# A change to a kernel

A Trainium2 kernel in Tile. Each change is traced through the code before it is run; then its result is given, and at the end why.

## The inputs

From the reference program:

~~~python
kernel_name = 'mk_prb_d1_jaxref_r4_2f3741'
_drawn_inputs = setup_inputs
def setup_inputs(seed: int=0):
    np.random.seed(seed)
    _w = jnp.asarray
    def _L0_attn_setup():
        import jax, jax.numpy as jnp
        import numpy as np
        B, N, C, H = (8, 1024, 256, 16)
        D = C // H
        EPS = 1e-12
        def _l2norm(x):
            n = jnp.sqrt(jnp.sum(x * x, axis=-1, keepdims=True))
            return x / jnp.maximum(n, EPS)
        key = jax.random.key(seed)
        ks = jax.random.split(key, 5)
        return {'x': jax.random.normal(ks[0], (B, N, C), dtype=jnp.float32), 'qkv_w': jax.random.normal(ks[1], (C, 3 * C), dtype=jnp.float32) * 0.02, 'qkv_b': jax.random.normal(ks[2], (3 * C,), dtype=jnp.float32) * 0.02, 'proj_w': jax.random.normal(ks[3], (C, C), dtype=jnp.float32) * 0.02, 'proj_b': jax.random.normal(ks[4], (C,), dtype=jnp.float32) * 0.02}
    _L0_attn_in = _L0_attn_setup()
    def _L0_ffn_setup():
        import jax, jax.numpy as jnp
        import numpy as np
        HIDDEN = 256
        INTER = 1024
        key = jax.random.key(seed)
        k1, k2, k3, k4, k5 = jax.random.split(key, 5)
        hidden_states = jax.random.normal(k1, (4, 512, HIDDEN), dtype=jnp.float32)
        W1 = jax.random.normal(k2, (HIDDEN, INTER), dtype=jnp.float32) * (1.0 / np.sqrt(HIDDEN))
        b1 = jax.random.normal(k3, (INTER,), dtype=jnp.float32) * 0.02
        W2 = jax.random.normal(k4, (INTER, HIDDEN), dtype=jnp.float32) * (1.0 / np.sqrt(INTER))
        b2 = jax.random.normal(k5, (HIDDEN,), dtype=jnp.float32) * 0.02
        return {'hidden_states': hidden_states, 'W1': W1, 'b1': b1, 'W2': W2, 'b2': b2}
    _L0_ffn_in = _L0_ffn_setup()
    _d = {'L0_attn_x': _L0_attn_in['x'], 'L0_attn_qkv_w': _L0_attn_in['qkv_w'], 'L0_attn_qkv_b': _L0_attn_in['qkv_b'], 'L0_attn_proj_w': _L0_attn_in['proj_w'], 'L0_attn_proj_b': _L0_attn_in['proj_b'], 'L0_ffn_W1': _L0_ffn_in['W1'], 'L0_ffn_b1': _L0_ffn_in['b1'], 'L0_ffn_W2': _L0_ffn_in['W2'], 'L0_ffn_b2': _L0_ffn_in['b2']}
    _x0 = _d['L0_attn_x']
    _d['L0_attn_x'] = jax.random.normal(jax.random.fold_in(jax.random.key(seed), 1), (8, 1024, 256), dtype=_x0.dtype)
    del _x0
    return _d
def setup_inputs(seed=0):
    import zlib
    import numpy as np
    out = dict(_drawn_inputs(seed))
    spreads = {}
    factors = {'L0_attn_proj_b': 6.418, 'L0_ffn_b1': 8.0, 'L0_ffn_b2': 6.418}
    for name, (base, spread) in spreads.items():
        noise = np.random.default_rng([zlib.crc32(name.encode()), seed]).standard_normal(out[name].shape)
        drawn = base * np.exp(spread * noise) if base else spread * noise
        out[name] = jnp.asarray(drawn.astype(out[name].dtype))
    for name, factor in factors.items():
        out[name] = (out[name] * factor).astype(out[name].dtype)
    return out
~~~

## The kernel

This version passes the check below.

~~~python
from contextlib import ExitStack
import concourse.bass as bass
import concourse.tile as tile
from concourse import mybir
from concourse.bass import ts
from concourse.masks import make_identity
from concourse._compat import with_exitstack
F32 = mybir.dt.float32
AF = mybir.ActivationFunctionType
ALU = mybir.AluOpType
AX = mybir.AxisListType
@with_exitstack
def kernel_body(
    ctx: ExitStack,
    tc: tile.TileContext,
    x: bass.AP,
    qkv_w: bass.AP,
    qkv_b: bass.AP,
    proj_w: bass.AP,
    proj_b: bass.AP,
    w1: bass.AP,
    b1: bass.AP,
    w2: bass.AP,
    b2: bass.AP,
    out: bass.AP,
):
    nc = tc.nc
    P = 128
    B, N, C = x.shape
    H, D = 16, 16
    assert H * D == C
    INTER = w1.shape[1]
    NT = N // P
    HT = NT // 2
    HN = N // 2
    KC = C // P
    FC = INTER // P
    G = P // D
    S = 32
    R = P // S
    NP, HP = NT // 2, HT // 2
    WARM = 15
    LN_EPS = 1e-5
    L2_EPS = 1e-12
    const = ctx.enter_context(tc.tile_pool(name="const", bufs=1))
    big = ctx.enter_context(tc.tile_pool(name="big", bufs=2))
    one = ctx.enter_context(tc.tile_pool(name="one", bufs=1))
    work = ctx.enter_context(tc.tile_pool(name="work", bufs=2))
    small = ctx.enter_context(tc.tile_pool(name="small", bufs=2))
    psum = ctx.enter_context(tc.tile_pool(name="psum", bufs=7, space=bass.MemoryType.PSUM))
    ps_mix = ctx.enter_context(tc.tile_pool(name="ps_mix", bufs=1, space=bass.MemoryType.PSUM))
    CJ = C // R
    def rows_v(v, b, n):
        return v[b].rearrange("(n p t) c -> n p t c", n=2, p=P)[n]
    def squares_v(v, b, n, j):
        return v[b].rearrange("(n s r t) (j c) -> n j s r t c", n=2, s=S, r=R, j=R)[n, j]
    def bank(shape, name):
        return psum.tile(shape, F32, tag="bank", name=name)
    xs, xqs, xns, xnTs, xSs, hTs, qks, qTs, mixes, Ms, hSs = ({} for _ in range(11))
    def load(b, cuts=(0, HT, NT)):
        if b not in xs:
            xs[b] = xns[b] = one.tile([P, NT, C], F32, tag=f"x{b % 2}", name=f"x_{b}")
        for i, j in zip(cuts, cuts[1:]):
            n = i // HT
            nc.sync.dma_start(
                out=xs[b][:, i:j, :],
                in_=rows_v(x, min(b, B - 1), n)[:, i - n * HT : j - n * HT, :],
            )
    def load_squares(b, halves=(0, 1)):
        xqs[b] = one.tile([P, 2, R, HT, CJ], F32, tag="xq", name=f"xq_{b}")
        for n in halves:
            for j in range(R):
                nc.sync.dma_start(out=xqs[b][ts(j, S), n], in_=squares_v(x, b, n, j))
    ctx.enter_context(tc.manual_schedule())
    wqkv_sb = const.tile([P, KC, 3 * C], F32, tag="wqkv", name="wqkv_sb")
    qkvb_sb = const.tile([P, 3 * C], F32, tag="qkvb", name="qkvb_sb")
    def load_wqkv(cols, queue=nc.sync):
        for k in range(KC):
            queue.dma_start(out=wqkv_sb[:, k, cols], in_=qkv_w[ts(k, P), cols])
    def load_qkvb(cols):
        nc.sync.dma_start(out=qkvb_sb[:, cols], in_=qkv_b[cols].partition_broadcast(P))
    of_qk, of_v = slice(0, 2 * C), slice(2 * C, 3 * C)
    load(0, (0, 1, 2, 4))
    load_qkvb(of_qk)
    load(0, (4, 6, 8))
    b1_rows = one.tile([FC, P], F32, tag="gT", name="b1_rows")
    nc.sync.dma_start(out=b1_rows, in_=b1.rearrange("(k p) -> k p", p=P))
    w1_sb = const.tile([P, KC, INTER], F32, tag="w1", name="w1_sb")
    for k in range(KC):
        nc.sync.dma_start(out=w1_sb[:, k, :], in_=w1[ts(k, P), :])
    load_wqkv(of_v)
    load_qkvb(of_v)
    projw_sb = const.tile([P, KC, C], F32, tag="projw", name="projw_sb")
    w2_sb = const.tile([P, FC, C], F32, tag="w2", name="w2_sb")
    ob = const.tile([P, 3, 2], F32, tag="ob", name="ob")
    def load_halves(dst, w):
        src = w.rearrange("(k p) (j m c) -> m j p k c", p=P, m=2, c=S)
        for m in range(2):
            for j in range(R):
                nc.sync.dma_start(out=dst[:, :, (m * R + j) * S : (m * R + j + 1) * S], in_=src[m, j])
    def load_rest():
        load_halves(projw_sb, proj_w)
        load_halves(w2_sb, w2)
        for i, v in enumerate((proj_b, b2)):
            for j in range(R):
                nc.sync.dma_start(
                    out=ob[ts(j, S), i, :],
                    in_=v.rearrange("(j m c) -> j c m", m=2, c=S)[j],
                )
    mean = one.tile([P, P], F32, tag="Mt", name="mean")
    nc.vector.memset(mean, 1.0 / P)
    ident = const.tile([P, P], F32, tag="ident", name="ident")
    make_identity(nc, ident)
    eps_sb = const.tile([P, 1], F32, tag="eps", name="eps_sb")
    nc.vector.memset(eps_sb, LN_EPS)
    root = const.tile([P, 1], F32, tag="root", name="root")
    nc.scalar.activation(root, eps_sb, AF.Sqrt)
    load_wqkv(of_qk, nc.scalar)
    ones = const.tile([P, 1], F32, tag="ones", name="ones")
    nc.vector.memset(ones, 1.0)
    blk = const.tile([P, G], F32, tag="blk", name="blk")
    nc.vector.tensor_reduce(blk, ident.rearrange("p (g d) -> p g d", d=D), AX.X, ALU.add)
    def sums_of_b(eng, blocks, t):
        b11, b12, b21, b22 = blocks
        for dst, p, q in (
            (t[0], b12, b11), (t[1], b22, t[0]), (b12, b22, b12), (t[2], b21, t[1]),
        ):
            eng.tensor_tensor(dst, p, q, ALU.subtract)
    def sums_of_a(eng, blocks, s1, s2, s4, s3=True):
        a11, a12, a21, a22 = blocks
        eng.tensor_tensor(s1, a21, a22, ALU.add)
        eng.tensor_tensor(s2, s1, a11, ALU.subtract)
        eng.tensor_tensor(s4, a12, s2, ALU.subtract)
        if s3:
            eng.tensor_tensor(a21, a11, a21, ALU.subtract)
    HM, FH, HC = INTER // 2, FC // 2, C // 2
    w1t = const.tile([P, 3, HM], F32, tag="w1t", name="w1t")
    w2t = const.tile([P, 3, FH, HC], F32, tag="w2t", name="w2t")
    def sums_of_w1():
        sums_of_b(
            nc.gpsimd, [w1_sb[:, k, ts(m, HM)] for k in range(2) for m in range(2)],
            [w1t[:, i, :] for i in range(3)],
        )
    def sums_of_w2():
        sums_of_b(
            nc.gpsimd, [w2_sb[:, ts(k, FH), ts(m, HC)] for k in range(2) for m in range(2)],
            [w2t[:, i, :, :] for i in range(3)],
        )
        nc.gpsimd.tensor_tensor(ob[:, 2, :], ob[:, 0, :], ob[:, 1, :], ALU.add)
    def halves(tt):
        return [tt[:, k, ts(n, HP), :, :] for n in range(2) for k in range(2)]
    def sums_of_x(b, part):
        a11, a12, a21, a22 = halves(xnTs[b])
        if part == 0:
            xSs[b] = [
                one.tile([P, HP, P, 2], F32, tag=f"xS{i}", name=f"xS{i}_{b}") for i in (1, 2)
            ]
            s1, s2 = xSs[b]
            nc.gpsimd.tensor_tensor(s1, a21, a22, ALU.add)
            nc.gpsimd.tensor_tensor(s2, s1, a11, ALU.subtract)
            if b > 0:
                s3_of_x(b)
        else:
            s4 = one.tile([P, HP, P, 2], F32, tag="xS4", name=f"xS4_{b}")
            nc.gpsimd.tensor_tensor(s4, a12, xSs[b][1], ALU.subtract)
            xSs[b].append(s4)
    def s3_of_x(b):
        a11, a12, a21, a22 = halves(xnTs[b])
        nc.gpsimd.tensor_tensor(a21, a11, a21, ALU.subtract)
    stats = {}
    def norm_stats(b, tiles):
        for _ in norm_stats_steps(b, tiles):
            pass
    def norm_stats_steps(b, tiles):
        xt, n = xs[b], len(tiles)
        st = work.tile([P, NT, 6], F32, tag="st", name=f"st_{b}_{tiles[0]}")[:, :n, :]
        mv = small.tile([P, NT, 2], F32, tag="mv", name=f"mv_{b}_{tiles[0]}")[:, :n, :]
        for i, t in enumerate(tiles):
            nc.vector.bn_stats(st[:, i, :], xt[:, t, :])
            yield
        for i in range(n):
            nc.vector.bn_aggr(mv[:, i, :], st[:, i, :])
        rstd = small.tile([P, NT], F32, tag="rstd", name=f"rstd_{b}_{tiles[0]}")[:, :n]
        nc.scalar.activation(rstd, mv[:, :, 1], AF.Sqrt, bias=eps_sb)
        for i, t in enumerate(tiles):
            stats[b, t] = i, mv, rstd
        yield
    def norm_scale(b, tiles, on_act):
        i, mv, rstd = stats[b, tiles[0]]
        nc.vector.reciprocal(rstd, rstd)
        if on_act:
            nmr = small.tile([P, NT], F32, tag="nmr", name=f"nmr_{b}_{i}")[:, : len(tiles)]
            nc.vector.scalar_tensor_tensor(nmr, mv[:, :, 0], -1.0, rstd, ALU.mult, ALU.mult)
            for t in tiles:
                stats[b, t] += (nmr,)
    def norm_apply(b, tiles):
        for t in tiles:
            xt, xn = xs[b][:, t, :], xns[b][:, t, :]
            i, mv, rstd, *nmr = stats.pop((b, t))
            if nmr:
                nc.scalar.activation(
                    xn, xt, AF.Identity, bias=nmr[0][:, i : i + 1], scale=rstd[:, i : i + 1]
                )
            else:
                nc.vector.tensor_scalar(
                    xn, xt, mv[:, i, 0:1], rstd[:, i : i + 1], ALU.subtract, ALU.mult
                )
    def turn_on_pe(dst, src, name, halves=(0, 1), copies=(nc.scalar.copy, nc.scalar.copy)):
        for h in halves:
            for kc in range(KC):
                tp = bank([P, HT, P], f"tp{name}_{h}_{kc}")
                for i in range(HT):
                    nc.tensor.transpose(tp[:, i, :], src[:, h * HT + i, ts(kc, P)], ident)
                copies[kc](
                    dst[:, kc, ts(h, HP), :, :].rearrange("p u m w -> p u w m"),
                    tp.rearrange("p (u w) m -> p u w m", w=2),
                )
    def turn(dst, src, name):
        sq = one.tile([P, R, KC, NP, S, 2], F32, tag="turn", name=f"turn_{name}")
        src = src[:, :, 0:C].rearrange("p (u w) (k j s) -> p j k u w s", w=2, k=KC, s=S)
        for j in range(R):
            nc.vector.transpose(sq[:, j, :, :, :, :].rearrange("p k u s w -> p k u w s"), src[:, j])
            for r in range(R):
                nc.sync.dma_start(
                    out=dst[ts(j, S), :, :, ts(r, S), :], in_=sq[ts(r, S), j, :, :, :, :]
                )
            yield
    turns = {}
    def turn_x(b):
        if b not in xnTs:
            xnTs[b] = big.tile([P, KC, NP, P, 2], F32, tag="xnT", name=f"xnT_{b}")
            turns["x", b] = turn(xnTs[b], xns[b], f"x_{b}")
        next(turns["x", b])
    def project(b, within={}, behind={}, held_to=0):
        xnT = xnTs[b]
        if b not in qks:
            qks[b] = one.tile([P, NT, 2 * C], F32, tag="qk", name=f"qk_{b}")
        qk = qks[b]
        late, held = [], []
        for h in range(2):
            ss = small.tile([P, HT, 2 * H], F32, tag="ssk" if h else "ssq", name=f"ss_{b}_{h}", bufs=1)
            for s in range(2):
                norms_of[b, h, s] = ss[:, :, ts(s, H)]
            for i in range(HT):
                t = h * HT + i
                pq = bank([P, 512], f"pq_{b}_{t}")
                for kc in range(KC):
                    nc.tensor.matmul(
                        pq, xnT[:, kc, t // 2, :, t % 2], wqkv_sb[:, kc, 0 : 2 * C],
                        start=(kc == 0), stop=(kc == KC - 1), skip_group_check=True,
                    )
                    if kc == 0:
                        within.get(t, lambda: None)()
                nc.vector.tensor_tensor(qk[:, t, :], pq, qkvb_sb[:, 0 : 2 * C], ALU.add)
                def square(t=t, ss=ss, i=i):
                    sq = work.tile([P, 2 * C], F32, tag="yt", name=f"sq_{b}_{t}")
                    nc.scalar.activation(sq, qk[:, t, :], AF.Square)
                    return lambda: nc.vector.tensor_reduce(
                        ss[:, i, :], sq.rearrange("p (g d) -> p g d", d=D), AX.X, ALU.add
                    )
                held.append(square)
                while held and t >= held_to:
                    late.append(held.pop(0)())
                    while len(late) > 1:
                        late.pop(0)()
                behind.get(t, lambda: None)()
        while late:
            late.pop(0)()
    norms_of = {}
    def invert(ss):
        nc.vector.tensor_scalar_max(ss, ss, L2_EPS * L2_EPS)
        nc.scalar.activation(ss, ss, AF.Sqrt)
        nc.vector.reciprocal(ss, ss)
    def norms_of_first(s):
        parts = [norms_of[0, h, s] for h in range(2)]
        for p in parts:
            nc.vector.tensor_scalar_max(p, p, L2_EPS * L2_EPS)
        yield
        for p in parts:
            nc.scalar.activation(p, p, AF.Sqrt)
        yield
        for p in parts:
            nc.vector.reciprocal(p, p)
        yield
    wt = const.tile([P, 3, C], F32, tag="wt", name="wt")
    dbias = const.tile([P, C], F32, tag="dbias", name="dbias")
    def sums_of_wqk():
        nc.gpsimd.tensor_tensor(dbias, qkvb_sb[:, 0:C], qkvb_sb[:, C : 2 * C], ALU.subtract)
        sums_of_b(
            nc.gpsimd, [wqkv_sb[:, k, ts(m, C)] for k in range(2) for m in range(2)],
            [wt[:, i, :] for i in range(3)],
        )
    def part_of_qk(b, n, g, m):
        return qks[b][:, n * HT + 2 * g : n * HT + 2 * g + 2, ts(m, C)]
    def squares_of(b, n, g, m, ss):
        sq = work.tile([P, 2, C], F32, tag="yt", name=f"sq_{b}_{n}_{g}_{m}")
        nc.scalar.activation(sq, part_of_qk(b, n, g, m), AF.Square)
        return lambda: nc.vector.tensor_reduce(
            ss[:, n * HT + 2 * g : n * HT + 2 * g + 2, :],
            sq.rearrange("p w (g d) -> p w g d", d=D), AX.X, ALU.add,
        )
    def project_by_sums(b):
        xnT, xS = xnTs[b], xSs[b]
        qks[b] = one.tile([P, NT, 2 * C], F32, tag="qk", name=f"qk_{b}")
        ss = small.tile([P, NT, H], F32, tag="ssk", name=f"ssk_{b}", bufs=1)
        a11, a12, s3, a22 = halves(xnT)
        s1, s2, s4 = xS
        b11, t3, b21, b22 = (wqkv_sb[:, k, ts(m, C)] for k in range(2) for m in range(2))
        t1, t2, t4 = (wt[:, i, :] for i in range(3))
        bq, bk = (
            qkvb_sb[:, ts(m, C)].unsqueeze(1).to_broadcast([P, 2, C]) for m in range(2)
        )
        def mm(dst, a, rhs, g, start, stop):
            for w in range(2):
                nc.tensor.matmul(
                    dst[:, w, :], a[:, g, :, w], rhs, start=start and w == 0, stop=stop,
                    skip_group_check=True,
                )
        def add(dst, p, q):
            nc.vector.tensor_tensor(dst, p, q, ALU.add)
            return dst
        def tmp(name, g):
            pool = work if name == "u2" else one
            return pool.tile([P, 2, C], F32, tag=name, name=f"{name}_q_{b}_{g}")
        banks = []
        for g, order in enumerate(("cade", "aedc")):
            banks.append({s: bank([P, 2, C], f"pq{s}_{b}_{g}") for s in order})
        u2s, late = [], []
        for g in range(2):
            a, c_, d, e = (banks[g][s] for s in "acde")
            mm(a, a11, b11, g, True, False)
            u1 = add(tmp("u1", g), a, bk)
            mm(e, s1, t1, g, True, False)
            mm(c_, s2, t2, g, True, True)
            u2 = add(tmp("u2", g), c_, u1)
            u2s.append(u2)
            mm(d, s3, t3, g, True, False)
            u3 = add(tmp("u3", g), d, u2)
            add(part_of_qk(b, 1, g, 1), e, u3)
            while late:
                late.pop(0)()
            late.append(squares_of(b, 1, g, 1, ss))
        for g in range(2):
            a, c_, d, e = (banks[g][s] for s in "acde")
            mm(a, a12, b21, g, False, True)
            add(part_of_qk(b, 0, g, 0), a, bq)
            mm(d, a22, t4, g, False, True)
            add(part_of_qk(b, 1, g, 0), d, u2s[g])
            mm(e, s4, b22, g, False, True)
            add(part_of_qk(b, 0, g, 1), e, u2s[g])
            while late:
                late.pop(0)()
            late.append(squares_of(b, 0, g, 1, ss))
        late.pop(0)()
        q1 = qks[b][:, HT:NT, 0:C]
        nc.gpsimd.tensor_tensor(
            q1, q1, dbias.unsqueeze(1).to_broadcast([P, HT, C]), ALU.add
        )
        invert(ss)
        for h in range(2):
            norms_of[b, h, 1] = ss[:, ts(h, HT), :]
            scale(nc.gpsimd, b, h, 1)
    def norms_of_q(b):
        ss = small.tile([P, NT, H], F32, tag="ssq", name=f"ssq_{b}", bufs=1)
        late = []
        for n in range(2):
            for g in range(2):
                late.append(squares_of(b, n, g, 0, ss))
                if len(late) == 2:
                    late.pop(0)()
        late.pop(0)()
        invert(ss)
        for h in range(2):
            norms_of[b, h, 0] = ss[:, ts(h, HT), :]
    def scale(eng, b, h, s):
        part = qks[b][:, ts(h, HT), ts(s, C)].rearrange("p t (g d) -> p t g d", d=D)
        eng.tensor_tensor(
            part, part,
            norms_of[b, h, s].unsqueeze(3).to_broadcast([P, HT, H, D]), ALU.mult,
        )
    def scale_q(b, h):
        scale(nc.vector, b, h, 0)
    def turn_q(b):
        if b not in qTs:
            qTs[b] = one.tile([P, KC, NP, P, 2], F32, tag="qT", name=f"qT_{b}")
            turns["q", b] = turn(qTs[b], qks[b], f"q_{b}")
        next(turns["q", b])
    def fold_bias_of_v():
        wv = wqkv_sb[:, :, of_v]
        of_rows = bank([P, C], "of_rows")
        nc.tensor.matmul(of_rows, mean, wv[:, 0, :], start=True, stop=True)
        yield
        a = one.tile([P, C], F32, tag="ksum", name="a")
        nc.vector.scalar_tensor_tensor(
            a, qkvb_sb[:, of_v], 1.0 / P, of_rows, ALU.mult, ALU.subtract
        )
        yield
        nc.vector.tensor_tensor(wv, wv, a.unsqueeze(1).to_broadcast([P, KC, C]), ALU.add)
        yield
    def shift(b):
        part = xns[b][:, :, 0:P]
        nc.scalar.activation(part, part, AF.Identity, bias=ones)
    def mix_g(b):
        qk, xn = qks[b], xns[b]
        gp = ps_mix.tile([P, KC, C], F32, tag="mix", name=f"gp_{b}")
        for f in range(KC):
            for t in range(NT):
                nc.tensor.matmul(
                    gp[:, f, :], xn[:, t, ts(f, P)], qk[:, t, C : 2 * C],
                    start=(t == 0), stop=(t == NT - 1),
                )
        gT = one.tile([P, KC, C], F32, tag="gT", name=f"gT_{b}")
        nc.scalar.copy(gT, gp)
        mixes[b] = gT
    gsums = {}
    def blocks_of_xn(b):
        return [xns[b][:, ts(n, HT), ts(f, P)] for f in range(KC) for n in range(2)]
    def blocks_of_kn(b):
        return [
            qks[b][:, ts(n, HT), C + f * P : C + (f + 1) * P] for n in range(2) for f in range(KC)
        ]
    def g_sums(b, part):
        a11, a12, a21, a22 = blocks_of_xn(b)
        b11, b12, b21, b22 = blocks_of_kn(b) if part else [None] * 4
        def tile_of(tag, name):
            return one.tile([P, HT, P], F32, tag=tag, name=f"g{name}_{b}")
        def sub(dst, p, q, op=ALU.subtract):
            nc.gpsimd.tensor_tensor(dst, p, q, op)
        if part == 0:
            s2 = tile_of("gs2", "s2")
            sub(a21, a11, a21)
            sub(s2, a22, a21)
            gsums[b] = [s2]
        elif part == 1:
            gs = one.tile([P, 4, HT, P], F32, tag="turn", name=f"gs_{b}")
            s1, s4, t1, t2 = (gs[:, i] for i in range(4))
            sub(t1, b12, b11)
            sub(s1, gsums[b][0], a11, ALU.add)
            sub(t2, b22, t1)
            sub(b12, b22, b12)
            gsums[b] += [s1, s4, t1, t2]
        else:
            s2, s1, s4, t1, t2 = gsums[b]
            t4 = tile_of("u1", "t4")
            sub(t4, b21, t2)
            sub(s4, a12, s2)
            gsums[b] = [s1, s2, s4, t1, t2, t4]
    def mix_g_by_sums(b):
        a11, a12, s3, a22 = blocks_of_xn(b)
        b11, t3, b21, b22 = blocks_of_kn(b)
        s1, s2, s4, t1, t2, t4 = gsums.pop(b)
        a = ps_mix.tile([P, P], F32, tag="mix", name=f"gpa_{b}")
        c_, d, e = (bank([P, P], f"gp{s}_{b}") for s in "cde")
        us = one.tile([P, 3, P], F32, tag="u3", name=f"u_g_{b}")
        def mm(dst, l, r, start, stop):
            for t in range(HT):
                nc.tensor.matmul(
                    dst, l[:, t, :], r[:, t, :], start=start and t == 0,
                    stop=stop and t == HT - 1, skip_group_check=True,
                )
        def add(dst, p, q):
            nc.vector.tensor_tensor(dst, p, q, ALU.add)
        mm(a, a11, b11, True, False)
        nc.scalar.copy(us[:, 0], a)
        mm(e, s1, t1, True, False)
        mm(c_, s2, t2, True, True)
        add(us[:, 1], c_, us[:, 0])
        mm(d, s3, t3, True, False)
        add(us[:, 2], d, us[:, 1])
        gT = one.tile([P, KC, C], F32, tag="gT", name=f"gT_{b}")
        add(gT[:, 1, P:C], e, us[:, 2])
        mm(a, a12, b21, False, True)
        nc.scalar.copy(gT[:, 0, 0:P], a)
        mm(d, a22, t4, False, True)
        add(gT[:, 1, 0:P], d, us[:, 1])
        mm(e, s4, b22, False, True)
        add(gT[:, 0, P:C], e, us[:, 1])
        mixes[b] = gT
    def mix_kv(b):
        gT = mixes.pop(b)
        kvp = ps_mix.tile([P, KC, P], F32, tag="mix", name=f"kvp_{b}")
        for c in range(KC):
            cols = slice(2 * C + c * P, 2 * C + (c + 1) * P)
            for f in range(KC):
                nc.tensor.matmul(
                    kvp[:, c, :], wqkv_sb[:, f, cols], gT[:, f, ts(c, P)],
                    start=(f == 0), stop=(f == KC - 1),
                )
        kvm = one.tile([P, KC, P], F32, tag="Mt", name=f"kvm_{b}")
        for c in range(KC):
            nc.vector.tensor_tensor(
                kvm[:, c, :].rearrange("p (g d) -> p g d", d=D),
                kvp[:, c, :].rearrange("p (g d) -> p g d", d=D),
                blk.unsqueeze(2).to_broadcast([P, G, D]), ALU.mult,
            )
        mixes[b] = kvm
    def mix_m(b):
        kvm = mixes.pop(b)
        mp = ps_mix.tile([P, KC, C], F32, tag="mix", name=f"mp_{b}")
        for c in range(KC):
            nc.tensor.matmul(mp[:, c, :], kvm[:, c, :], projw_sb[:, c, :], start=True, stop=True)
        M = one.tile([P, KC, C], F32, tag="M", name=f"M_{b}")
        Mt = one.tile([P, 3, HC], F32, tag="Mt", name=f"Mt_{b}")
        Ms[b] = M, Mt
        nc.vector.tensor_copy(M, mp)
        sums_of_b(
            nc.gpsimd, [M[:, k, ts(m, HC)] for k in range(2) for m in range(2)],
            [Mt[:, i, :] for i in range(3)],
        )
    def hidden(b):
        xnT, xS = xnTs[b], xSs[b]
        hT = one.tile([P, FC, NP, P, 2], F32, tag="hT", name=f"hT_{b}")
        hTs[b] = hT
        a11, a12, s3, a22 = halves(xnT)
        s1, s2, s4 = xS
        hSs[b] = hS = one.tile([P, 3, FH + 1, HP, P, 2], F32, tag="hS", name=f"hS_{b}")
        def mm(dst, lhsT, rhs, start, stop):
            nc.tensor.matmul(dst, lhsT, rhs, start=start, stop=stop, skip_group_check=True)
        def block(i, n, m):
            return hT[:, i + m * FH, ts(n, HP), :, :]
        def relu(i, n, m, src):
            fc = i + m * FH
            nc.scalar.activation(
                block(i, n, m), src, AF.Relu, bias=b1_sb[:, fc : fc + 1]
            )
        def add(dst, p, q):
            nc.vector.tensor_tensor(dst, p, q, ALU.add)
            return dst
        def tmp(name):
            pool = work if name[:2] == "u2" else one
            return pool.tile([P, HP, P, 2], F32, tag=name[:2], name=f"{name}_{b}")
        held = {}
        def first(i):
            a, c_, d = (bank([P, HP, P, 2], f"ph{s}_{b}_{i}") for s in "acd")
            lo = ts(i, P)
            mm(a, w1_sb[:, 0, lo], a11, True, False)
            u1 = tmp(f"u1_{i}")
            nc.scalar.copy(u1, a)
            mm(c_, w1t[:, 1, lo], s2, True, True)
            u2 = add(tmp(f"u2_{i}"), c_, u1)
            mm(d, w1_sb[:, 0, HM + i * P : HM + (i + 1) * P], s3, True, False)
            u3 = add(tmp(f"u3_{i}"), d, u2)
            held[i] = [a, d, u2, u3]
        def fifth(i):
            e = bank([P, HP, P, 2], f"phe_{b}_{i}")
            mm(e, w1t[:, 0, ts(i, P)], s1, True, False)
            relu(i, 1, 1, add(block(i, 1, 1), e, held[i].pop()))
            held[i].append(e)
        def last(i):
            a, d, u2, e = held.pop(i)
            lo = ts(i, P)
            mm(a, w1_sb[:, 1, lo], a12, False, True)
            relu(i, 0, 0, a)
            mm(d, w1t[:, 2, lo], a22, False, True)
            relu(i, 1, 0, add(block(i, 1, 0), d, u2))
            mm(e, w1_sb[:, 1, HM + i * P : HM + (i + 1) * P], s4, False, True)
            relu(i, 0, 1, add(block(i, 0, 1), e, u2))
        def sums_of_h(i):
            sums_of_a(
                nc.vector if b == B - 1 and i == FH - 1 else nc.gpsimd,
                [block(i, n, k) for n in range(2) for k in range(2)],
                *(hS[:, s, i] for s in range(3)),
            )
        by_sums = b < B - 1
        small_steps = first_steps(b) if b == 0 else later_steps(b)
        steps = [lambda: first(0), lambda: fifth(0)]
        for i in range(FH):
            if i + 1 < FH:
                steps += [lambda i=i: first(i + 1)]
            steps += [lambda i=i: last(i)]
            if i + 1 < FH:
                steps += [lambda i=i: fifth(i + 1)]
        of_h = {3: (0,), 6: (1,), 9: () if by_sums else (2,), 11: (2, 3) if by_sums else (3,)}
        for n, step in enumerate(steps):
            step()
            if by_sums and n == 10:
                sums_of_x(b + 1, 0)
            if by_sums and n == 11:
                sums_of_x(b + 1, 1)
            for i in of_h.get(n, ()):
                sums_of_h(i)
            for small in small_steps.get(n, ()):
                small()
    def first_steps(b):
        lo, hi, fold = range(HT), range(HT, NT), fold_bias_of_v()
        of_k, of_q = norms_of_first(1), norms_of_first(0)
        return {
            0: [lambda: load_squares(b), lambda: norm_apply(b + 1, lo)],
            1: [lambda: next(of_k)] * 3 + [lambda h=h: scale(nc.gpsimd, b, h, 1) for h in range(2)],
            2: [lambda: shift(b)],
            4: [
                lambda: norm_stats(b + 1, hi), lambda: norm_scale(b + 1, hi, True),
                lambda: norm_apply(b + 1, hi), lambda: next(of_q), lambda: next(of_q),
                lambda: next(of_q), lambda: mix_g(b), lambda: next(fold),
            ] + [lambda: turn_x(b + 1)] * R,
            5: [sums_of_w2, lambda: next(fold), lambda: next(fold)],
            6: [lambda: shift(b + 1), lambda: scale_q(b, 0)],
            7: [lambda: mix_kv(b)],
            8: [lambda: g_sums(b + 1, 0), lambda: scale_q(b, 1)],
            10: [lambda: mix_m(b)],
            11: [lambda: load(b + 2)],
        }
    def later_steps(b):
        return {
            0: [lambda: g_sums(b + 1, 0)] if b + 1 < B else [],
            1: [lambda: mix_kv(b)],
            2: [lambda: scale_q(b, 0)],
            3: [lambda: scale_q(b, 1)],
            4: [lambda: mix_m(b)],
            5: [lambda: turn_q(b)],
            6: [lambda: turn_q(b)],
            7: [lambda: turn_q(b)],
            8: [lambda: turn_q(b)],
            11: [lambda: sums_of_q(b)],
        }
    def sums_of_q(b):
        sums_of_a(
            nc.vector if b == B - 1 else nc.gpsimd,
            halves(qTs[b]), *(hSs[b][:, s, FH] for s in range(3)),
        )
    def product(dst, lhs, rhs, start, stop):
        for n, (l, r) in enumerate(zip(lhs, rhs)):
            nc.tensor.matmul(
                dst, l, r, start=start and n == 0, stop=stop and n == len(lhs) - 1,
                skip_group_check=True,
            )
    def second(b, early=lambda: None, between=lambda: None):
        xq, hT, hS, qT, (M, Mt) = xqs[b], hTs[b], hSs[b], qTs[b], Ms[b]
        a11, a12, s3, a22 = (
            [hT[:, i + k * FH, ts(n, HP), :, :] for i in range(FH)] + [qT[:, k, ts(n, HP), :, :]]
            for n in range(2) for k in range(2)
        )
        s1, s2, s4 = ([hS[:, s, i] for i in range(FH + 1)] for s in range(3))
        b11, t3, b21, b22 = (
            [w2_sb[:, i + k * FH, ts(m, HC)] for i in range(FH)] + [M[:, k, ts(m, HC)]]
            for k in range(2) for m in range(2)
        )
        t1, t2, t4 = ([w2t[:, s, i, :] for i in range(FH)] + [Mt[:, s, :]] for s in range(3))
        def tmp(name):
            pool = work if name in ("u2", "yt") else one
            return pool.tile([P, HP, P, 2], F32, tag=name, name=f"{name}_o_{b}")
        def add(dst, p, q):
            nc.vector.tensor_tensor(dst, p, q, ALU.add)
            return dst
        def turn_back(n, m, y):
            yt = tmp("yt").rearrange("p a b c -> p (a b c)").rearrange(
                "p (u w r c) -> p u w r c", w=2, r=R, c=S
            )
            nc.vector.transpose(
                yt.rearrange("p u w r c -> p u r w c"),
                y.rearrange("p u (s r) w -> p u r w s", r=R),
            )
            xh = xq[:, n, :, :, ts(m, S)].rearrange("p r t c -> p t r c")
            nc.gpsimd.tensor_tensor(xh, xh, yt.rearrange("p u w r c -> p (u w) r c"), ALU.add)
        def join(n, m, bank_, u):
            y = tmp("y")
            nc.vector.scalar_tensor_tensor(y, bank_, ob[:, 2, m : m + 1], u, ALU.add, ALU.add)
            turn_back(n, m, y)
        def store(n):
            for j in range(R):
                nc.sync.dma_start(out=squares_v(out, b, n, j), in_=xq[ts(j, S), n])
        def back_on_pe(m, y, tiles, name):
            tp = bank([P, HT, R, S], f"tp{name}_{b}")
            for t in tiles:
                nc.tensor.transpose(
                    tp[:, t].rearrange("p j c -> p (j c)"), y[:, t // 2, :, t % 2], ident
                )
            xh = xs[B].rearrange("p (n t) (j m c) -> n m p t j c", n=2, m=2, c=S)[1, m]
            at = slice(tiles[0], tiles[-1] + 1)
            nc.vector.tensor_tensor(xh[:, at], xh[:, at], tp[:, at], ALU.add)
        a, c_, d, e = (bank([P, HP, P, 2], f"po{s}_{b}") for s in "acde")
        if b < B - 1:
            parts = [lambda r: r]
        else:
            parts = [lambda r: r[:, 0], lambda r: r[:, 1, :, 0], lambda r: r[:, 1, :, 1]]
        ds = [parts[0](d)] + [
            part(bank([P, HP, P, 2], f"po{s}_{b}")) for s, part in zip("fg", parts[1:])
        ]
        product(a, b11, a11, True, False)
        u1 = tmp("u1")
        nc.scalar.copy(u1, a)
        product(c_, t2, s2, True, True)
        u2 = add(tmp("u2"), c_, u1)
        early()
        u3 = tmp("u3")
        for du, part in zip(ds, parts):
            product(du, t3, [part(r) for r in s3], True, False)
            add(part(u3), du, part(u2))
        between()
        product(e, t1, s1, True, False)
        if b < B - 1:
            join(1, 1, e, u3)
        else:
            y22 = tmp("u1")
            nc.vector.scalar_tensor_tensor(y22, e, ob[:, 2, 1:2], u3, ALU.add, ALU.add)
        yield
        product(a, b21, a12, False, True)
        y = tmp("y")
        nc.scalar.activation(y, a, AF.Identity, bias=ob[:, 2, 0:1])
        turn_back(0, 0, y)
        product(e, b22, s4, False, True)
        join(0, 1, e, u2)
        store(0)
        if b < B - 1:
            product(d, t4, a22, False, True)
            join(1, 0, d, u2)
            store(1)
        else:
            back_on_pe(1, y22, range(HT), "o22")
            y21 = tmp("y")
            def last_store(t, n):
                nc.scalar.dma_start(
                    out=rows_v(out, b, 1)[:, t : t + n, :], in_=xs[B][:, HT + t : HT + t + n, :]
                )
            for k in range(len(ds) + 1):
                if k < len(ds):
                    part = parts[k]
                    product(ds[k], t4, [part(r) for r in a22], False, True)
                    nc.vector.scalar_tensor_tensor(
                        part(y21), ds[k], ob[:, 2, 0:1], part(u2), ALU.add, ALU.add
                    )
                if k == 1:
                    back_on_pe(0, y21, (0, 1), "o21_0")
                    last_store(0, 2)
                elif k > 1:
                    back_on_pe(0, y21, (k,), f"o21_{k}")
                    last_store(k, 1)
        yield
    warm = bank([P, HT, P], "warm")
    nc.tensor.matmul(warm[:, 0, :], mean, mean, start=True, stop=True)
    def keep_warm(n):
        for i in range(n):
            nc.tensor.transpose(warm[:, i % HT, :], ident, ident)
    keep_warm(WARM)
    xnTs[0] = big.tile([P, KC, NP, P, 2], F32, tag="xnT", name="xnT_0")
    def turn_tile(t):
        tp = bank([P, KC, P], f"tpx_{t}")
        for kc in range(KC):
            nc.tensor.transpose(tp[:, kc, :], xns[0][:, t, ts(kc, P)], ident)
        nc.scalar.copy(xnTs[0][:, :, t // 2, :, t % 2], tp)
    def scale_and_apply(t):
        norm_scale(0, (t,), False)
        norm_apply(0, (t,))
    norm_stats(0, (0,))
    scale_and_apply(0)
    turn_tile(0)
    keep_warm(3)
    norm_stats(0, (1,))
    norm_stats(0, (2,))
    scale_and_apply(1)
    norm_stats(0, (3,))
    scale_and_apply(2)
    scale_and_apply(3)
    sums_of_w1()
    b1_sb = const.tile([P, FC], F32, tag="b1", name="b1_sb")
    def tiles_2_3():
        for t in (2, 3):
            turn_tile(t)
        norm_stats(0, (4, 5))
        norm_stats(0, (6, 7))
        norm_scale(0, (4, 5), True)
        norm_scale(0, (6, 7), True)
        norm_apply(0, (4, 5))
        norm_apply(0, (6, 7))
    def tiles_4_to_7():
        for t in range(HT, NT):
            turn_tile(t)
        b1_ps = bank([P, FC], "b1_ps")
        nc.tensor.transpose(b1_ps, b1_rows, ident[:FC, :FC])
        nc.vector.tensor_copy(b1_sb, b1_ps)
        sums_of_x(0, 0)
        sums_of_x(0, 1)
    load(1)
    of_next = norm_stats_steps(1, range(HT))
    project(
        0, {0: lambda: turn_tile(1), 1: tiles_2_3, 3: tiles_4_to_7},
        {t: lambda n=n: [next(of_next) for _ in range(n)] for t, n in ((4, 1), (5, 1), (6, 1), (7, 2))},
        3,
    )
    norm_scale(1, range(HT), True)
    s3_of_x(0)
    sums_of_wqk()
    load_rest()
    for b in range(B):
        if b > 0:
            load_squares(b, (0,) if b == B - 1 else (0, 1))
            if b + 2 < B:
                load(b + 2)
            if b == B - 1:
                load(B, (HT, NT))
        hidden(b)
        if b == 0:
            qTs[0] = one.tile([P, KC, NP, P, 2], F32, tag="qT", name="qT_0")
            turn_on_pe(qTs[0], qks[0], "q_0")
            sums_of_q(0)
        if b + 1 < B:
            project_by_sums(b + 1)
            g_sums(b + 1, 1)
            def early():
                if b + 2 < B:
                    norm_stats(b + 2, range(NT))
                    norm_scale(b + 2, range(NT), True)
            def between():
                g_sums(b + 1, 2)
                norms_of_q(b + 1)
            out_parts = second(b, early, between)
        else:
            out_parts = second(b)
        next(out_parts)
        if b + 1 < B:
            mix_g_by_sums(b + 1)
        if b + 2 < B:
            norm_apply(b + 2, range(NT))
            for _ in range(R):
                turn_x(b + 2)
        next(out_parts)
        if b + 2 < B:
            shift(b + 2)
_INS = [
    "L0_attn_x", "L0_attn_qkv_w", "L0_attn_qkv_b", "L0_attn_proj_w", "L0_attn_proj_b",
    "L0_ffn_W1", "L0_ffn_b1", "L0_ffn_W2", "L0_ffn_b2",
]
_OUTS = [((8, 1024, 256), "float32")]
def kernel(**inputs):
    import numpy as _np
    import concourse.bacc as _bacc
    import concourse.tile as _tile
    from concourse import mybir as _mybir
    from concourse.bass_utils import run_bass_kernel_spmd as _run
    nc = _bacc.Bacc("TRN2", target_bir_lowering=False, num_devices=1)
    arrays, args = {}, []
    for name in _INS:
        a = _np.ascontiguousarray(inputs[name])
        arrays[f"in_{name}_dram"] = a
        args.append(nc.dram_tensor(f"in_{name}_dram", a.shape, _mybir.dt.from_np(a.dtype), kind="ExternalInput").ap())
    for i, (shape, dtype) in enumerate(_OUTS):
        dt = _mybir.dt.from_np(_np.dtype(dtype))
        args.append(nc.dram_tensor(f"out_{i}_dram", shape, dt, kind="ExternalOutput").ap())
    with _tile.TileContext(nc) as tc:
        kernel_body(tc, *args)
    r = _run(nc, [arrays], core_ids=[0])
    got = tuple(r.results[0][f"out_{i}_dram"] for i in range(len(_OUTS)))
    return got[0]
~~~

## The check

Each version is built for the chip and then run in the instruction-level simulator with its race detector on. The run must end, and the outputs must be finite and agree with the reference within bounds. A version can fail by a data race, a semaphore race, a deadlock, NaN or inf, wrong values, a read of memory that it has not written, or a refusal by the build. The simulator fills memory that was never written with NaN and refuses most reads of bytes that still belong to an earlier tile. Tile gives a tile its slot at its first write; tiles of one tag take their slots in the order in which the code first writes them, while other ready work may be reordered; a deadlock over slots is found when the kernel is built.

## Change 1, to the kernel above

~~~diff
--- before.py
+++ after.py
@@ -99,8 +99,8 @@
             for j in range(R):
                 nc.sync.dma_start(out=dst[:, :, (m * R + j) * S : (m * R + j + 1) * S], in_=src[m, j])
     def load_rest():
+        load_halves(w2_sb, w2)
         load_halves(projw_sb, proj_w)
-        load_halves(w2_sb, w2)
         for i, v in enumerate((proj_b, b2)):
             for j in range(R):
                 nc.sync.dma_start(
@@ -146,6 +146,7 @@
             nc.gpsimd, [w2_sb[:, ts(k, FH), ts(m, HC)] for k in range(2) for m in range(2)],
             [w2t[:, i, :, :] for i in range(3)],
         )
+    def sum_of_biases():
         nc.gpsimd.tensor_tensor(ob[:, 2, :], ob[:, 0, :], ob[:, 1, :], ALU.add)
     def halves(tt):
         return [tt[:, k, ts(n, HP), :, :] for n in range(2) for k in range(2)]
@@ -205,16 +206,6 @@
                 nc.vector.tensor_scalar(
                     xn, xt, mv[:, i, 0:1], rstd[:, i : i + 1], ALU.subtract, ALU.mult
                 )
-    def turn_on_pe(dst, src, name, halves=(0, 1), copies=(nc.scalar.copy, nc.scalar.copy)):
-        for h in halves:
-            for kc in range(KC):
-                tp = bank([P, HT, P], f"tp{name}_{h}_{kc}")
-                for i in range(HT):
-                    nc.tensor.transpose(tp[:, i, :], src[:, h * HT + i, ts(kc, P)], ident)
-                copies[kc](
-                    dst[:, kc, ts(h, HP), :, :].rearrange("p u m w -> p u w m"),
-                    tp.rearrange("p (u w) m -> p u w m", w=2),
-                )
     def turn(dst, src, name):
         sq = one.tile([P, R, KC, NP, S, 2], F32, tag="turn", name=f"turn_{name}")
         src = src[:, :, 0:C].rearrange("p (u w) (k j s) -> p j k u w s", w=2, k=KC, s=S)
@@ -236,7 +227,7 @@
         if b not in qks:
             qks[b] = one.tile([P, NT, 2 * C], F32, tag="qk", name=f"qk_{b}")
         qk = qks[b]
-        late, held = [], []
+        late, held, adds = [], [], []
         for h in range(2):
             ss = small.tile([P, HT, 2 * H], F32, tag="ssk" if h else "ssq", name=f"ss_{b}_{h}", bufs=1)
             for s in range(2):
@@ -251,7 +242,13 @@
                     )
                     if kc == 0:
                         within.get(t, lambda: None)()
-                nc.vector.tensor_tensor(qk[:, t, :], pq, qkvb_sb[:, 0 : 2 * C], ALU.add)
+                adds.append(
+                    lambda t=t, pq=pq: nc.vector.tensor_tensor(
+                        qk[:, t, :], pq, qkvb_sb[:, 0 : 2 * C], ALU.add
+                    )
+                )
+                while adds and t > 0:
+                    adds.pop(0)()
                 def square(t=t, ss=ss, i=i):
                     sq = work.tile([P, 2 * C], F32, tag="yt", name=f"sq_{b}_{t}")
                     nc.scalar.activation(sq, qk[:, t, :], AF.Square)
@@ -299,9 +296,8 @@
             ss[:, n * HT + 2 * g : n * HT + 2 * g + 2, :],
             sq.rearrange("p w (g d) -> p w g d", d=D), AX.X, ALU.add,
         )
-    def project_by_sums(b):
+    def project_by_sums(b, within=()):
         xnT, xS = xnTs[b], xSs[b]
-        qks[b] = one.tile([P, NT, 2 * C], F32, tag="qk", name=f"qk_{b}")
         ss = small.tile([P, NT, H], F32, tag="ssk", name=f"ssk_{b}", bufs=1)
         a11, a12, s3, a22 = halves(xnT)
         s1, s2, s4 = xS
@@ -330,12 +326,18 @@
             a, c_, d, e = (banks[g][s] for s in "acde")
             mm(a, a11, b11, g, True, False)
             u1 = add(tmp("u1", g), a, bk)
+            for step in within[:1] if g == 0 else ():
+                step()
             mm(e, s1, t1, g, True, False)
             mm(c_, s2, t2, g, True, True)
             u2 = add(tmp("u2", g), c_, u1)
             u2s.append(u2)
             mm(d, s3, t3, g, True, False)
             u3 = add(tmp("u3", g), d, u2)
+            if g == 0:
+                for step in within[1:]:
+                    step()
+                qks[b] = one.tile([P, NT, 2 * C], F32, tag="qk", name=f"qk_{b}")
             add(part_of_qk(b, 1, g, 1), e, u3)
             while late:
                 late.pop(0)()
@@ -378,8 +380,6 @@
             part, part,
             norms_of[b, h, s].unsqueeze(3).to_broadcast([P, HT, H, D]), ALU.mult,
         )
-    def scale_q(b, h):
-        scale(nc.vector, b, h, 0)
     def turn_q(b):
         if b not in qTs:
             qTs[b] = one.tile([P, KC, NP, P, 2], F32, tag="qT", name=f"qT_{b}")
@@ -593,19 +593,20 @@
                 lambda: norm_apply(b + 1, hi), lambda: next(of_q), lambda: next(of_q),
                 lambda: next(of_q), lambda: mix_g(b), lambda: next(fold),
             ] + [lambda: turn_x(b + 1)] * R,
-            5: [sums_of_w2, lambda: next(fold), lambda: next(fold)],
-            6: [lambda: shift(b + 1), lambda: scale_q(b, 0)],
+            5: [lambda: next(fold), lambda: next(fold), sums_of_wqk, sum_of_biases]
+            + [lambda h=h: scale(nc.gpsimd, b, h, 0) for h in range(2)],
+            6: [lambda: shift(b + 1)],
             7: [lambda: mix_kv(b)],
-            8: [lambda: g_sums(b + 1, 0), lambda: scale_q(b, 1)],
-            10: [lambda: mix_m(b)],
-            11: [lambda: load(b + 2)],
+            8: [lambda: g_sums(b + 1, 0)],
+            10: [lambda: mix_m(b), lambda: turn_q(b)],
+            11: [lambda: turn_q(b), lambda: load(b + 2)],
         }
     def later_steps(b):
         return {
             0: [lambda: g_sums(b + 1, 0)] if b + 1 < B else [],
             1: [lambda: mix_kv(b)],
-            2: [lambda: scale_q(b, 0)],
-            3: [lambda: scale_q(b, 1)],
+            2: [lambda: scale(nc.vector, b, 0, 0)],
+            3: [lambda: scale(nc.vector, b, 1, 0)],
             4: [lambda: mix_m(b)],
             5: [lambda: turn_q(b)],
             6: [lambda: turn_q(b)],
@@ -651,14 +652,16 @@
                 y.rearrange("p u (s r) w -> p u r w s", r=R),
             )
             xh = xq[:, n, :, :, ts(m, S)].rearrange("p r t c -> p t r c")
-            nc.gpsimd.tensor_tensor(xh, xh, yt.rearrange("p u w r c -> p (u w) r c"), ALU.add)
+            eng = nc.vector if b == B - 1 and m == 1 else nc.gpsimd
+            eng.tensor_tensor(xh, xh, yt.rearrange("p u w r c -> p (u w) r c"), ALU.add)
         def join(n, m, bank_, u):
             y = tmp("y")
             nc.vector.scalar_tensor_tensor(y, bank_, ob[:, 2, m : m + 1], u, ALU.add, ALU.add)
             turn_back(n, m, y)
         def store(n):
             for j in range(R):
-                nc.sync.dma_start(out=squares_v(out, b, n, j), in_=xq[ts(j, S), n])
+                queue = nc.scalar if b == B - 1 and j % 2 else nc.sync
+                queue.dma_start(out=squares_v(out, b, n, j), in_=xq[ts(j, S), n])
         def back_on_pe(m, y, tiles, name):
             tp = bank([P, HT, R, S], f"tp{name}_{b}")
             for t in tiles:
@@ -742,12 +745,21 @@
         norm_scale(0, (t,), False)
         norm_apply(0, (t,))
     norm_stats(0, (0,))
-    scale_and_apply(0)
-    turn_tile(0)
-    keep_warm(3)
-    norm_stats(0, (1,))
+    norm_scale(0, (0,), False)
+    i, mv, rstd = stats.pop((0, 0))
+    for kc in range(KC):
+        part = xs[0][:, 0, ts(kc, P)]
+        nc.vector.tensor_scalar(part, part, mv[:, i, 0:1], rstd[:, i : i + 1], ALU.subtract, ALU.mult)
+    norm_stats_1 = norm_stats_steps(0, (1,))
+    for kc in range(KC):
+        tp = bank([P, P], f"tpx_0_{kc}")
+        nc.tensor.transpose(tp, xns[0][:, 0, ts(kc, P)], ident)
+        nc.scalar.copy(xnTs[0][:, kc, 0, :, 0], tp)
+        for _ in norm_stats_1:
+            pass
+    keep_warm(2)
+    scale_and_apply(1)
     norm_stats(0, (2,))
-    scale_and_apply(1)
     norm_stats(0, (3,))
     scale_and_apply(2)
     scale_and_apply(3)
@@ -756,12 +768,10 @@
     def tiles_2_3():
         for t in (2, 3):
             turn_tile(t)
-        norm_stats(0, (4, 5))
-        norm_stats(0, (6, 7))
-        norm_scale(0, (4, 5), True)
-        norm_scale(0, (6, 7), True)
-        norm_apply(0, (4, 5))
-        norm_apply(0, (6, 7))
+        for pair in ((4, 5), (6, 7)):
+            norm_stats(0, pair)
+            norm_scale(0, pair, True)
+            norm_apply(0, pair)
     def tiles_4_to_7():
         for t in range(HT, NT):
             turn_tile(t)
@@ -778,9 +788,9 @@
         3,
     )
     norm_scale(1, range(HT), True)
+    load_rest()
     s3_of_x(0)
-    sums_of_wqk()
-    load_rest()
+    sums_of_w2()
     for b in range(B):
         if b > 0:
             load_squares(b, (0,) if b == B - 1 else (0, 1))
@@ -790,11 +800,13 @@
                 load(B, (HT, NT))
         hidden(b)
         if b == 0:
-            qTs[0] = one.tile([P, KC, NP, P, 2], F32, tag="qT", name="qT_0")
-            turn_on_pe(qTs[0], qks[0], "q_0")
-            sums_of_q(0)
+            def last_turn():
+                turn_q(0)
+                sums_of_q(0)
+            project_by_sums(1, [lambda: turn_q(0), last_turn])
+        elif b + 1 < B:
+            project_by_sums(b + 1)
         if b + 1 < B:
-            project_by_sums(b + 1)
             g_sums(b + 1, 1)
             def early():
                 if b + 2 < B:
~~~

### Trace

1. Hunks in order.
- `load_rest`: `w2_sb` is loaded before `projw_sb`.
- The `ob[:, 2, :]` add moves into `sum_of_biases`.
- `turn_on_pe` is removed (4 "bank" tiles, ScalarE copies).
- `project`: the add of `pq_0_0` into `qk` is deferred to t = 1.
- `project_by_sums`: gains `within`; `qks[b]` (tag "qk") is allocated later.
- `scale_q` is removed.
- `first_steps`: step 5 gets `sums_of_wqk`, `sum_of_biases` and q scaling on GpSimd; steps 10 and 11 get `turn_q(0)` (tags "turn", "qT").
- `later_steps`: `scale` inlined.
- `turn_back` engine and `store` queue change for b = 7.
- Prologue: tile 0 is normalised and turned by `kc`; stats reordered (tags "st", "mv", "rstd", "nmr").
- `load_rest` earlier; `sums_of_w2` in the prologue; `project_by_sums(1, [...])`.

2. How often is `turn_q(0)` called? The body of `turn` is `for j in range(R): ... yield`, with R = 128 / 32 = 4. Each `next` runs one j. The calls for b = 0 are: step 10 (j = 0), step 11 (j = 1), `within[:1]` at g = 0 (j = 2), `last_turn` (j = 3). Four calls, so partitions 0 to 127 of `qT_0` are written before `sums_of_q(0)` reads `halves(qTs[0])`. `hidden` has 2 + 3·3 + 1 = 12 steps, n = 0 to 11, so keys 10 and 11 exist.

3. Which `qk` does the generator read? `turn(qTs[b], qks[b], ...)` binds `qks[0]` at step 10. `qk_1` shares the single "qk" slot. It is now created after `within[1:]`, and first written by `add(part_of_qk(b, 1, g, 1), e, u3)`. The last reader of `qk_0`, the transpose for j = 3, stands before that add on VectorE, and needs only `turn_q_0`, which already has its slot. No use of `qks[1]` precedes the allocation: `part_of_qk` is first called on the next line. No cycle forms here.

4. The "turn" slot, one buffer. Order for b = 0: `turn_x_1` (step 4, four calls, all its DMAs issued), `turn_q_0` (step 10), then `gs_1` in `g_sums(1, 1)` after `project_by_sums`. `gs_1` waits for the DMAs of j = 3 on the sync queue. Ahead of them stands `load(2)` from step 11, writing `x_2` under tag "x0". It waits for the readers of `x_0`: `shift(0)` at step 2 and `mix_g(0)` at step 4, both issued long before. The chain resolves.

5. Is q scaled before it is turned? `scale(nc.gpsimd, b, h, 0)` at step 5 reads `norms_of[0, h, 0]`, finished by three `next(of_q)` at step 4. Operands are `qk_0` and `ss`, both SBUF, so GpSimd may take them; the Trainium skill, page "PSUM — Partial Sum Buffer", bars GpSimd only from PSUM operands. Both halves are scaled once, five steps before j = 0. The layout written by `turn` is `[P, KC, NP, P, 2]`, the form `second` reads for b ≥ 1. `small_0_1` under "ssk" is last read by this scale, before `ssk_1` is written in `invert`'s producers.

6. `sums_of_wqk` at step 5. It overwrites the block `wqkv_sb[:, 0, 256:512]`. Its last reader in raw form is the matmul of `project(0)` at t = 7. The first reader of `wt` and `dbias` is `project_by_sums(1)`, after `hidden(0)`. The fold touches columns 512 to 767 only. Values are the same.

7. `sums_of_w2` now follows `load_rest()` in program order, so `w2_sb` has its writers first, and it is called once, having left step 5. `ob[:, 0:2]` is written in `load_rest`; `ob[:, 2]` at step 5; the first reader is in `second(0)`. `projw_sb` is read at step 10.

8. PSUM count in `project`, 7 slots. `pq_0_0` stays live until t = 1. At t = 0: `pq_0_0`, `tpx_1`. At t = 1: `pq_0_1`, `tpx_2`, `tpx_3`. With `warm`, `tpx_0_0` and `tpx_0_1` counted as well the total is 8, but those three are released by the last `keep_warm` transpose and by ScalarE copies that wait on nothing later. Both adds run at t = 1 in order 0, 1. `square` for t = 0 is held until `held_to` = 3, so `qk[:, 0]` is written first.

9. Does the deferred add meet a VectorE cycle? Ahead of it stand the stats of `tiles_2_3`, which need `x_0` tiles 4 to 7 and ScalarE's Sqrt. ScalarE's earlier copies need PE transposes of tiles 2 and 3, which need free banks, and step 8 shows them. Nothing there waits on the add.

10. PSUM in `project_by_sums(1)`. The inserted steps use VectorE, DMA and GpSimd, and take no bank. Eight banks rotate through seven slots in first-write order a0, e0, c0, d0, a1, e1, c1, d1; c0 is released by `u2 = add(..., c_, u1)` before d1 needs a slot. That add sits behind the j = 2 transpose, whose inputs are ready. `sums_of_q(0)` on GpSimd waits for the qT DMAs, writes `hS[:, s, FH]`, and blocks no VectorE instruction ahead of those DMAs.

11. Prologue slots. "rstd" and "mv" have 2 buffers. Order: stats 0, scale and apply 0, stats 1, apply 1, stats 2, stats 3, apply 2, apply 3, then pairs (4,5) and (6,7) each complete. At most two are live. `norm_stats_1` is drained at kc = 0 and is empty at kc = 1; it sets `stats[0, 1]` before its last `yield`. `stats.pop((0, 0))` gives three items because `on_act` is False. The name `i` becomes an outer variable; the functions using `i` bind their own.

12. The split turn of tile 0. `tp` is `[128, 128]`, and the destination `xnTs[0][:, kc, 0, :, 0]` is `[128, 128]` with step 2. For kc = 0 and 1 together these are the bytes that `turn_tile(0)` wrote. Each `tp` has its own bank. Stats for tile 0 are read from both halves before either `tensor_scalar` overwrites them.

13. Batch 7. In `turn_back` with m = 1, VectorE adds `xh` and `yt`, both starting at partition 0, so the same-quadrant rule of the Trainium skill, page "VectorE: DVE Perf Modes", is met. The call is `join(0, 1, e, u2)`, n = 0, the half that `load_squares(7, (0,))` loads. `store(0)` with j = 1, 3 goes to the ScalarE queue, a plain fp32 copy; the four j slices of `out` are disjoint columns, and `last_store` covers the other rows.

14. Space: no tag or shape is added, so the totals stay.

15. Weighing. No fault is certain or traced. The riskiest new access is the read of `qk_0` by the j = 3 transpose inside `project_by_sums(1)`; it is closed by `qks[b] = one.tile(...)` standing after `for step in within[1:]`. The second is the deferred add, closed by `while adds and t > 0`. The forecast is a pass.

Verdict before the run: it passes the check (chance of passing: 85 in 100).

### Result

The version passed the check. It also gave the right result on a Trainium2 chip.

## Why change 1 passed

A near version deadlocked:

~~~text
DeadlockException: Deadlock detected!
Tile qk_1_611 (needed by I-640, InstTensorTensor from kernel.py::317) is waiting for a slot of tag 'qk' of pool 'one' (bufs=1); all of that tag's slots are held by qk_0_186.
If the tiles on a line above must be live at the same time, raise bufs= for their tag or give some of them another tag.
  line 845, in kernel: with _tile.TileContext(nc) as tc:
~~~

From that version to this one:

~~~diff
--- before.py
+++ after.py
@@ -299,5 +299,4 @@
     def project_by_sums(b, within=()):
         xnT, xS = xnTs[b], xSs[b]
-        qks[b] = one.tile([P, NT, 2 * C], F32, tag="qk", name=f"qk_{b}")
         ss = small.tile([P, NT, H], F32, tag="ssk", name=f"ssk_{b}", bufs=1)
         a11, a12, s3, a22 = halves(xnT)
@@ -328,5 +327,5 @@
             mm(a, a11, b11, g, True, False)
             u1 = add(tmp("u1", g), a, bk)
-            for step in within[g : g + 1]:
+            for step in within[:1] if g == 0 else ():
                 step()
             mm(e, s1, t1, g, True, False)
@@ -336,4 +335,8 @@
             mm(d, s3, t3, g, True, False)
             u3 = add(tmp("u3", g), d, u2)
+            if g == 0:
+                for step in within[1:]:
+                    step()
+                qks[b] = one.tile([P, NT, 2 * C], F32, tag="qk", name=f"qk_{b}")
             add(part_of_qk(b, 1, g, 1), e, u3)
             while late:
@@ -753,5 +756,6 @@
         nc.tensor.transpose(tp, xns[0][:, 0, ts(kc, P)], ident)
         nc.scalar.copy(xnTs[0][:, kc, 0, :, 0], tp)
-        next(norm_stats_1)
+        for _ in norm_stats_1:
+            pass
     keep_warm(2)
     scale_and_apply(1)
@@ -797,6 +801,8 @@
         hidden(b)
         if b == 0:
-            project_by_sums(1, [lambda: turn_q(0)] * 2)
-            sums_of_q(0)
+            def last_turn():
+                turn_q(0)
+                sums_of_q(0)
+            project_by_sums(1, [lambda: turn_q(0), last_turn])
         elif b + 1 < B:
             project_by_sums(b + 1)
~~~

The tightest place is tag "qk" in pool `one`, which has a single slot, as the message states (`bufs=1`). By the check's rule a tile gets its slot at its first write. For `qk_1` that write is `add(part_of_qk(b, 1, g, 1), e, u3)` at g = 0 on VectorE. It cannot start until `qk_0` has been read for the last time.

The change puts two reads of `qk_0`, the transposes for j = 2 and j = 3 of `turn_q(0)`, into `project_by_sums(1)`, also on VectorE. The Trainium skill, page "PSUM — Partial Sum Buffer", states that this engine's queue is strict FIFO. So both transposes must be issued before the add. `if g == 0: for step in within[1:]: step()` places j = 3, inside `last_turn`, just ahead of it.

The near version used `within[g : g + 1]`, which issued j = 3 at g = 1, behind the add. The message fits: `qk_1_611`, needed by the `InstTensorTensor` I-640, waits for the slot held by `qk_0_186`. The message does not name the pending reader, but the j = 3 transpose is the only access to `qk_0` that the near version issues after that add.

The same add stood in the kernel before the change. There `turn_on_pe` read `qks[0]` before `project_by_sums(1)` began.

The trace in hindsight. Step 3 decided it: the j = 3 transpose stands before the first write of `qk_1` on VectorE, the order that the near version broke.

Step 15 credits the wrong line: "closed by `qks[b] = one.tile(...)` standing after `for step in within[1:]`". The slot is taken at the first write, so the closing fact is that `add(part_of_qk(b, 1, g, 1), e, u3)` follows that loop. Moving the `tile()` call alone was not run.

Step 5 names "`small_0_1`"; the tile is `ss_0_1`.

The counts of 4 turns, 12 steps and 8 banks in 7 slots hold on recount. The build and the chip run settle the slot chains of steps 4, 8 and 10.

To carry over. When reads of an old tile are moved into the code that fills the next tile of the same one-slot tag, check that the last such read is issued before the new tile's first write when both are on the same engine and `tc.manual_schedule()` fixes its order. Count the calls trip by trip, and go by the first write rather than the `tile()` call.
